# A change to a kernel

A Trainium2 kernel in raw Bass. Each change is traced through the code before it is run; then its result is given, and at the end why.

## The inputs

The reference program's inputs, by name, type and shape:

~~~text
r_dense_features: float32 [512, 128]
ids: int32 [512, 26]
tbl_0: float32 [1250, 128]
tbl_1: float32 [125000, 128]
tbl_2: float32 [12500, 128]
tbl_3: float32 [1000, 128]
tbl_4: float32 [1250, 128]
tbl_5: float32 [1250, 128]
tbl_6: float32 [1250, 128]
tbl_7: float32 [1250, 128]
tbl_8: float32 [1000, 128]
tbl_9: float32 [12500, 128]
tbl_10: float32 [1250, 128]
tbl_11: float32 [1250, 128]
tbl_12: float32 [12500, 128]
tbl_13: float32 [1250, 128]
tbl_14: float32 [1000, 128]
tbl_15: float32 [12500, 128]
tbl_16: float32 [1000, 128]
tbl_17: float32 [1250, 128]
tbl_18: float32 [12500, 128]
tbl_19: float32 [1000, 128]
tbl_20: float32 [12500, 128]
tbl_21: float32 [12500, 128]
tbl_22: float32 [1000, 128]
tbl_23: float32 [1000, 128]
tbl_24: float32 [1000, 128]
tbl_25: float32 [1000, 128]
W_top1: float32 [607, 512]
b_top1: float32 [512]
W_top2: float32 [512, 256]
b_top2: float32 [256]
W_top3: float32 [256, 1]
~~~

## The kernel

This version passes the check below.

~~~python
import concourse.bass as bass
from concourse import mybir
from contextlib import ExitStack
B, D = 512, 128
NTBL = 26
F = NTBL + 1
P = 128
NT = B // P
HID1, HID2 = 512, 256
NPAIR = F * (F - 1) // 2
NDIFF = (F - 1) // 2
FW = F + NDIFF
FROWS = 9
KT = F // FROWS
PK = FROWS * NDIFF
QUAD = 32
NQ = P // QUAD
HALF = QUAD // 2
GRP = 4
GROUPS = [(a, min(GRP, NTBL - a)) for a in range(0, NTBL, GRP)]
NG = len(GROUPS)
def pair_rows():
    rows = []
    for f in range(F):
        for d in range(1, NDIFF + 1):
            g = (f + d) % F
            lo, hi = min(f, g), max(f, g)
            rows.append(lo * F - lo * (lo + 1) // 2 + hi - lo - 1)
    return rows
def dlrm_tower(nc, ids, dense, tables, w1pairs, w1dense, b1, w2, b2, w3, out):
    fp32 = mybir.dt.float32
    i32 = mybir.dt.int32
    ALU = mybir.AluOpType
    ACT = mybir.ActivationFunctionType
    ctx = ExitStack()
    with ctx:
        def sb(name, shape, dt=fp32):
            return ctx.enter_context(nc.sbuf_tensor(name, shape, dt))
        def bank(name):
            return ctx.enter_context(nc.psum_tensor(name, [P, 512], fp32))
        def sem(name):
            return ctx.enter_context(nc.semaphore(name))
        gram_dram = nc.dram_tensor("gram_dram", [NT, F, FW, P], fp32, kind="Internal").ap()
        ids_sb = sb("ids_sb", [P, NT, NTBL], i32)
        dense_sb = sb("dense_sb", [P, NT, D])
        rows = sb("rows", [P, NT, NTBL, D])
        XT = sb("XT", [P, NT, P * F + QUAD - F])
        denseT = sb("denseT", [P, NT, P])
        gram = sb("gram", [P, 2, FW, QUAD])
        Z = sb("Z", [PK, NT, KT, P])
        w1p = sb("w1p", [PK, KT, HID1])
        w1d = sb("w1d", [P, 2, HID1])
        w1s = sb("w1s", [P, HID1])
        w2_sb = sb("w2_sb", [P, HID1 // P, HID2])
        w3_sb = sb("w3_sb", [P, HID2 // P])
        b1_sb = sb("b1_sb", [P, HID1 // P])
        b2_sb = sb("b2_sb", [P, HID2 // P])
        h1 = sb("h1", [P, 2, HID1 // P, P])
        h2 = sb("h2", [P, 2, HID2 // P, P])
        y_sb = sb("y_sb", [1, B])
        ident = sb("ident", [P, P])
        tp_bank = [bank("tp0"), bank("tp1")]
        gram_bank = [bank("gram0"), bank("gram1")]
        h1_bank = [bank("h1a"), bank("h1b")]
        h2_bank = bank("h2b")
        ids_in = sem("ids_in")
        dense_in = sem("dense_in")
        w1_in = sem("w1_in")
        w_in = sem("w_in")
        rows_in = [[sem(f"rows_in{t}_{j}") for j in range(NG)] for t in range(NT)]
        id_zero = sem("id_zero")
        ident_ready = sem("ident_ready")
        pad_ready = sem("pad_ready")
        w1s_ready = sem("w1s_ready")
        transposed = sem("transposed")
        xt_dve = sem("xt_dve")
        xt_act = sem("xt_act")
        gram_done = sem("gram_done")
        gram_dve = sem("gram_dve")
        gram_act = sem("gram_act")
        gram_out = [sem(f"gram_out{t}") for t in range(NT)]
        z_in = [sem(f"z_in{t}") for t in range(NT)]
        h1_done = sem("h1_done")
        h1_act = sem("h1_act")
        h1_dve = sem("h1_dve")
        h2_done = sem("h2_done")
        h2_act = sem("h2_act")
        y_done = sem("y_done")
        y_dve = sem("y_dve")
        out_done = sem("out_done")
        def fill(t, j):
            return 1 + t * NG + j
        def dve_fills(n):
            return (n + 1) // 2
        def act_fills(n):
            return n // 2
        def xt_view(t):
            return XT[:, t, 0:P * F].rearrange("d (s f) -> d f s", f=F)
        block = ctx.enter_context(nc.Block())
        @block.sync
        def _(sp):
            sp.dma_start(ids_sb[:, :, :], ids.rearrange("(t p) f -> p t f", p=P)).then_inc(ids_in, 16)
            sp.dma_start(dense_sb[:, :, :], dense.rearrange("(t p) d -> p t d", p=P)).then_inc(dense_in, 16)
            sp.dma_start(w1d[:, :, :], w1dense.rearrange("(a p) n -> p a n", p=P)).then_inc(w1_in, 16)
            sp.dma_start(w1p[:, :, :], w1pairs.rearrange("(k p) n -> p k n", p=PK)).then_inc(w_in, 16)
            sp.dma_start(w2_sb[:, :, :], w2.rearrange("(c p) n -> p c n", p=P)).then_inc(w_in, 16)
            sp.dma_start(b1_sb[:, :], b1).then_inc(w_in, 16)
            sp.dma_start(b2_sb[:, :], b2).then_inc(w_in, 16)
            sp.dma_start(w3_sb[:, :], w3).then_inc(w_in, 16)
            for t in range(NT):
                sp.wait_ge(gram_dve, t + 1)
                sp.wait_ge(gram_act, t + 1)
                for q in range(NQ):
                    sp.dma_start(gram_dram[t, :, :, q * QUAD:(q + 1) * QUAD],
                                 gram[q * QUAD:q * QUAD + F, t % 2, :, :]).then_inc(gram_out[t], 16)
                sp.wait_ge(gram_out[t], 16 * NQ)
                for k in range(KT):
                    f0 = k * FROWS
                    src = bass.AP(gram_dram.tensor, ((t * F + f0) * FW + f0 + 1) * P,
                                  [[(FW + 1) * P, FROWS], [P, NDIFF], [1, P]])
                    sp.dma_start(Z[:, t, k, :], src).then_inc(z_in[t], 16)
            sp.wait_ge(y_dve, NT)
            sp.dma_start(out, y_sb[:, :]).then_inc(out_done, 16)
            sp.wait_ge(out_done, 16)
        @block.gpsimd
        def _(pool):
            nc.gpsimd.memset(ident[:, :], 0.0).then_inc(id_zero, 1)
            pool.wait_ge(id_zero, 1)
            nc.gpsimd.affine_select(out=ident[:, :], in_=ident[:, :], compare_op=ALU.not_equal, fill=1.0,
                                    base=0, pattern=[[-1, P]], channel_multiplier=1).then_inc(ident_ready, 1)
            pool.wait_ge(ids_in, 16)
            for t in range(NT):
                for j, (a, n) in enumerate(GROUPS):
                    for f in range(a, a + n):
                        pool.indirect_dma_start(
                            rows[:, t, f, :], None, tables[f],
                            bass.IndirectOffsetOnAxis(ap=ids_sb[:, t, f:f + 1], axis=0)).then_inc(rows_in[t][j], 16)
        @block.tensor
        def _(pe):
            def transposes(t, j):
                n = fill(t, j)
                a, cnt = GROUPS[j]
                pe.wait_ge(rows_in[t][j], 16 * cnt)
                if n % 2 == 0:
                    pe.wait_ge(xt_dve, dve_fills(n))
                elif n > 1:
                    pe.wait_ge(xt_act, act_fills(n))
                for c in range(cnt):
                    last = nc.tensor.transpose(tp_bank[n % 2][:, c * P:(c + 1) * P], rows[:, t, a + c, :], ident[:, :])
                last.then_inc(transposed, 1)
            def grams(t):
                n = fill(t, NG)
                pe.wait_ge(xt_dve, dve_fills(n))
                pe.wait_ge(xt_act, act_fills(n))
                for h in range(2):
                    if t >= 1:
                        pe.wait_ge(gram_dve if h == 0 else gram_act, t)
                    for s in range(HALF):
                        for q in range(NQ):
                            p = QUAD * q + HALF * h + s
                            last = nc.tensor.matmul(
                                gram_bank[h][QUAD * q:QUAD * (q + 1), s * F:(s + 1) * F],
                                XT[:, t, p * F:p * F + QUAD], XT[:, t, p * F:(p + 1) * F], start=True, stop=True)
                    last.then_inc(gram_done, 1)
            def mlp(t):
                pe.wait_ge(z_in[t], 16 * KT)
                for m in range(HID1 // P):
                    if m % 2 == 0 and t >= 1:
                        pe.wait_ge(h1_act if m == 0 else h1_dve, t)
                    ps = h1_bank[m // 2][:, (m % 2) * P:(m % 2 + 1) * P]
                    nc.tensor.matmul(ps, w1s[:, m * P:(m + 1) * P], denseT[:, t, :], start=True, stop=False)
                    for k in range(KT):
                        last = nc.tensor.matmul(ps, w1p[:, k, m * P:(m + 1) * P], Z[:, t, k, :],
                                                start=False, stop=(k == KT - 1))
                    if m % 2:
                        last.then_inc(h1_done, 1)
                pe.wait_ge(h1_act, t + 1)
                pe.wait_ge(h1_dve, t + 1)
                if t >= 1:
                    pe.wait_ge(y_dve, t)
                for m in range(HID2 // P):
                    for k in range(HID1 // P):
                        last = nc.tensor.matmul(h2_bank[:, m * P:(m + 1) * P], w2_sb[:, k, m * P:(m + 1) * P],
                                                h1[:, t % 2, k, :], start=(k == 0), stop=(k == HID1 // P - 1))
                last.then_inc(h2_done, 1)
                pe.wait_ge(h2_act, t + 1)
                for k in range(HID2 // P):
                    last = nc.tensor.matmul(h2_bank[0:1, HID2:HID2 + P], w3_sb[:, k:k + 1], h2[:, t % 2, k, :],
                                            start=(k == 0), stop=(k == HID2 // P - 1))
                last.then_inc(y_done, 1)
            pe.wait_ge(ident_ready, 1)
            pe.wait_ge(dense_in, 16)
            for t in range(NT):
                last = nc.tensor.transpose(tp_bank[0][:, t * P:(t + 1) * P], dense_sb[:, t, :], ident[:, :])
            last.then_inc(transposed, 1)
            pe.wait_ge(pad_ready, 1)
            pe.wait_ge(w1s_ready, 1)
            pe.wait_ge(w_in, 16 * 5)
            for t in range(NT):
                for j in range(NG):
                    transposes(t, j)
                    if j == 2 and t >= 1:
                        mlp(t - 1)
                grams(t)
            mlp(NT - 1)
        @block.vector
        def _(dve):
            def empty_fill(t, j):
                n = fill(t, j)
                a, cnt = GROUPS[j]
                dve.wait_ge(transposed, n + 1)
                nc.vector.tensor_copy(xt_view(t)[:, 1 + a:1 + a + cnt, :],
                                      tp_bank[0][:, 0:cnt * P].rearrange("d (f s) -> d f s", f=cnt)).then_inc(xt_dve, 1)
            nc.vector.memset(XT[:, :, P * F:], 0.0).then_inc(pad_ready, 1)
            dve.wait_ge(transposed, 1)
            nc.vector.tensor_copy(XT[:, :, 0:P * F].rearrange("d t (s f) -> d t s f", f=F)[:, :, :, 0],
                                  tp_bank[0][:, :].rearrange("d (t s) -> d t s", t=NT))
            nc.vector.tensor_copy(denseT[:, :, :], tp_bank[0][:, :].rearrange("d (t s) -> d t s", t=NT)).then_inc(xt_dve, 1)
            dve.wait_ge(w1_in, 16)
            nc.vector.tensor_add(w1s[:, :], w1d[:, 0, :], w1d[:, 1, :]).then_inc(w1s_ready, 1)
            def h1_relu(t):
                dve.wait_ge(h1_done, 2 * t + 2)
                for m in (2, 3):
                    last = nc.vector.tensor_scalar(h1[:, t % 2, m, :], h1_bank[1][:, (m - 2) * P:(m - 1) * P],
                                                   b1_sb[:, m:m + 1], 0.0, ALU.add, ALU.max)
                last.then_inc(h1_dve, 1)
            def y_copy(t):
                dve.wait_ge(y_done, t + 1)
                nc.vector.tensor_copy(y_sb[0:1, t * P:(t + 1) * P], h2_bank[0:1, HID2:HID2 + P]).then_inc(y_dve, 1)
            dve.wait_ge(w_in, 16 * 5)
            for t in range(NT):
                for j in range(NG):
                    if fill(t, j) % 2 == 0:
                        empty_fill(t, j)
                    if j == 2 and t >= 1:
                        h1_relu(t - 1)
                        y_copy(t - 1)
                dve.wait_ge(gram_done, 2 * t + 1)
                if t >= 2:
                    dve.wait_ge(gram_out[t - 2], 16 * NQ)
                g = gram_bank[0][:, 0:HALF * F].rearrange("p (s g) -> p g s", g=F)
                nc.vector.tensor_copy(gram[:, t % 2, 0:F, 0:HALF], g)
                nc.vector.tensor_copy(gram[:, t % 2, F:FW, 0:HALF], g[:, 0:NDIFF, :]).then_inc(gram_dve, 1)
            h1_relu(NT - 1)
            y_copy(NT - 1)
        @block.scalar
        def _(act):
            def empty_fill(t, j):
                n = fill(t, j)
                a, cnt = GROUPS[j]
                act.wait_ge(transposed, n + 1)
                nc.scalar.copy(xt_view(t)[:, 1 + a:1 + a + cnt, :],
                               tp_bank[1][:, 0:cnt * P].rearrange("d (f s) -> d f s", f=cnt)).then_inc(xt_act, 1)
            def relus(t):
                act.wait_ge(h1_done, 2 * t + 1)
                for m in (0, 1):
                    last = nc.scalar.activation(h1[:, t % 2, m, :], h1_bank[0][:, m * P:(m + 1) * P], ACT.Relu,
                                                bias=b1_sb[:, m:m + 1])
                last.then_inc(h1_act, 1)
                act.wait_ge(h2_done, t + 1)
                for m in range(HID2 // P):
                    last = nc.scalar.activation(h2[:, t % 2, m, :], h2_bank[:, m * P:(m + 1) * P], ACT.Relu,
                                                bias=b2_sb[:, m:m + 1])
                last.then_inc(h2_act, 1)
            act.wait_ge(w_in, 16 * 5)
            for t in range(NT):
                for j in range(NG):
                    if fill(t, j) % 2:
                        empty_fill(t, j)
                    if j == 2 and t >= 1:
                        relus(t - 1)
                act.wait_ge(gram_done, 2 * t + 2)
                if t >= 2:
                    act.wait_ge(gram_out[t - 2], 16 * NQ)
                g = gram_bank[1][:, 0:HALF * F].rearrange("p (s g) -> p g s", g=F)
                nc.scalar.copy(gram[:, t % 2, 0:F, HALF:], g)
                nc.scalar.copy(gram[:, t % 2, F:FW, HALF:], g[:, 0:NDIFF, :]).then_inc(gram_act, 1)
            relus(NT - 1)
def kernel(**inputs):
    import numpy as np
    import concourse.bacc as bacc
    from concourse import mybir as mb
    from concourse.bass_utils import run_bass_kernel_spmd
    nc = bacc.Bacc("TRN2", target_bir_lowering=False, num_devices=1)
    w1 = np.asarray(inputs["W_top1"])
    laid = {
        "ids": np.asarray(inputs["ids"]),
        "dense": np.asarray(inputs["r_dense_features"]),
        "w1pairs": w1[D:D + NPAIR][pair_rows()],
        "w1dense": np.concatenate([w1[0:D], w1[D + NPAIR:]], axis=0),
        "b1": np.asarray(inputs["b_top1"]).reshape(HID1 // P, P).T,
        "w2": np.asarray(inputs["W_top2"]),
        "b2": np.asarray(inputs["b_top2"]).reshape(HID2 // P, P).T,
        "w3": np.asarray(inputs["W_top3"]).reshape(HID2 // P, P).T,
    }
    for f in range(NTBL):
        laid[f"tbl_{f}"] = np.asarray(inputs[f"tbl_{f}"])
    arrays, aps = {}, {}
    for name, a in laid.items():
        a = np.ascontiguousarray(a)
        arrays[f"in_{name}"] = a
        aps[name] = nc.dram_tensor(f"in_{name}", a.shape, mb.dt.from_np(a.dtype), kind="ExternalInput").ap()
    out = nc.dram_tensor("out_0", (1, B), mb.dt.float32, kind="ExternalOutput").ap()
    dlrm_tower(nc, aps["ids"], aps["dense"], [aps[f"tbl_{f}"] for f in range(NTBL)], aps["w1pairs"],
               aps["w1dense"], aps["b1"], aps["w2"], aps["b2"], aps["w3"], out)
    r = run_bass_kernel_spmd(nc, [arrays], core_ids=[0])
    return r.results[0]["out_0"].reshape(B, 1)
~~~

## The check

Each version is built for the chip and then run in the instruction-level simulator with its race detector on. The run must end, and the outputs must be finite and agree with the reference within bounds. A version can fail by a data race, a semaphore race, a deadlock, NaN or inf, wrong values, a read of memory that it has not written, or a refusal by the build. The simulator fills memory that was never written with NaN and refuses most reads of bytes that still belong to an earlier tile.

## Change 1, to the kernel above

~~~diff
--- before.py
+++ after.py
@@ -2,11 +2,24 @@
 from concourse import mybir
 from contextlib import ExitStack
 B, D = 512, 128
-NTBL = 26
+ROWS = [1250, 125000, 12500, 1000, 1250, 1250, 1250, 1250, 1000, 12500, 1250, 1250, 12500, 1250, 1000, 12500,
+        1000, 1250, 12500, 1000, 12500, 12500, 1000, 1000, 1000, 1000]
+NTBL = len(ROWS)
 F = NTBL + 1
 P = 128
 NT = B // P
+HOT = [f for f in range(NTBL) if ROWS[f] == min(ROWS)]
+COLD = [f for f in range(NTBL) if f not in HOT]
+ORDER = HOT + COLD
+NH, NC = len(HOT), len(COLD)
+HROWS = min(ROWS)
+HJ = 8
+HP = HROWS // HJ
+ACT_J = [6, 7]
+DVE_J = [j for j in range(HJ) if j not in ACT_J]
+PE_J = [0, 1, 6, 2, 3, 7, 4, 5]
 HID1, HID2 = 512, 256
+M1, M2 = HID1 // P, HID2 // P
 NPAIR = F * (F - 1) // 2
 NDIFF = (F - 1) // 2
 FW = F + NDIFF
@@ -15,20 +28,27 @@
 PK = FROWS * NDIFF
 QUAD = 32
 NQ = P // QUAD
-HALF = QUAD // 2
+SPB = 8
+NB = QUAD // SPB
 GRP = 4
-GROUPS = [(a, min(GRP, NTBL - a)) for a in range(0, NTBL, GRP)]
+GROUPS = [(a, min(GRP, NC - a)) for a in range(0, NC, GRP)]
 NG = len(GROUPS)
+FILLS = [(t, j) for t in range(NT) for j in range(NG)]
+W_LOADS = 5
+def due(o):
+    return max(0, (7 * o) // 5)
 def pair_rows():
+    place = [0] + [1 + t for t in ORDER]
     rows = []
     for f in range(F):
         for d in range(1, NDIFF + 1):
-            g = (f + d) % F
-            lo, hi = min(f, g), max(f, g)
+            a, b = place[f], place[(f + d) % F]
+            lo, hi = min(a, b), max(a, b)
             rows.append(lo * F - lo * (lo + 1) // 2 + hi - lo - 1)
     return rows
 def dlrm_tower(nc, ids, dense, tables, w1pairs, w1dense, b1, w2, b2, w3, out):
     fp32 = mybir.dt.float32
+    fp32r = mybir.dt.float32r
     i32 = mybir.dt.int32
     ALU = mybir.AluOpType
     ACT = mybir.ActivationFunctionType
@@ -42,42 +62,68 @@
             return ctx.enter_context(nc.semaphore(name))
         gram_dram = nc.dram_tensor("gram_dram", [NT, F, FW, P], fp32, kind="Internal").ap()
         ids_sb = sb("ids_sb", [P, NT, NTBL], i32)
+        ids_f = sb("ids_f", [P, NT, NH])
+        idsT = sb("idsT", [NH, B], fp32r)
         dense_sb = sb("dense_sb", [P, NT, D])
-        rows = sb("rows", [P, NT, NTBL, D])
-        XT = sb("XT", [P, NT, P * F + QUAD - F])
+        rows = sb("rows", [P, NT, NC, D])
+        XT = sb("XT", [P, NT, P, QUAD])
         denseT = sb("denseT", [P, NT, P])
-        gram = sb("gram", [P, 2, FW, QUAD])
+        table = sb("table", [HP, 2, HJ, D])
+        high = sb("high", [HP, 2, HJ, D], fp32r)
+        low = sb("low", [HP, 2, HJ, D], fp32r)
+        onehot = sb("onehot", [HP, HJ, B], fp32r)
+        dist = sb("dist", [HP, 2, B])
+        row_id = sb("row_id", [HP, HJ])
+        row_id_i = sb("row_id_i", [HP, HJ], i32)
+        minus_row_id = sb("minus_row_id", [HP, HJ])
+        gram = sb("gram", [P, 2, 2, FW, QUAD])
         Z = sb("Z", [PK, NT, KT, P])
         w1p = sb("w1p", [PK, KT, HID1])
         w1d = sb("w1d", [P, 2, HID1])
         w1s = sb("w1s", [P, HID1])
-        w2_sb = sb("w2_sb", [P, HID1 // P, HID2])
-        w3_sb = sb("w3_sb", [P, HID2 // P])
-        b1_sb = sb("b1_sb", [P, HID1 // P])
-        b2_sb = sb("b2_sb", [P, HID2 // P])
-        h1 = sb("h1", [P, 2, HID1 // P, P])
-        h2 = sb("h2", [P, 2, HID2 // P, P])
+        w2_sb = sb("w2_sb", [P, M1, HID2])
+        w3_sb = sb("w3_sb", [P, M2])
+        b1_sb = sb("b1_sb", [P, M1])
+        b2_sb = sb("b2_sb", [P, M2])
+        h1 = sb("h1", [P, M1, P])
+        h2 = sb("h2", [P, M2, P])
         y_sb = sb("y_sb", [1, B])
         ident = sb("ident", [P, P])
+        ident_r = sb("ident_r", [NH, NH], fp32r)
         tp_bank = [bank("tp0"), bank("tp1")]
         gram_bank = [bank("gram0"), bank("gram1")]
         h1_bank = [bank("h1a"), bank("h1b")]
         h2_bank = bank("h2b")
+        look_bank = gram_bank
+        bcast_bank = h1_bank
+        idsT_bank = h2_bank
         ids_in = sem("ids_in")
         dense_in = sem("dense_in")
+        table_in = [sem("table_in0"), sem("table_in1")]
         w1_in = sem("w1_in")
         w_in = sem("w_in")
         rows_in = [[sem(f"rows_in{t}_{j}") for j in range(NG)] for t in range(NT)]
         id_zero = sem("id_zero")
         ident_ready = sem("ident_ready")
+        iota_ready = sem("iota_ready")
+        row_id_ready = sem("row_id_ready")
+        ids_f_ready = sem("ids_f_ready")
+        idsT_ready = sem("idsT_ready")
+        idsT_used = sem("idsT_used")
         pad_ready = sem("pad_ready")
         w1s_ready = sem("w1s_ready")
+        high_ready = sem("high_ready")
+        low_ready = sem("low_ready")
+        bcast_ready = sem("bcast_ready")
+        dist_ready = sem("dist_ready")
+        hot_dve = sem("hot_dve")
+        hot_act = sem("hot_act")
+        hot_used = sem("hot_used")
+        look_out = sem("look_out")
         transposed = sem("transposed")
-        xt_dve = sem("xt_dve")
-        xt_act = sem("xt_act")
+        xt_in = sem("xt_in")
         gram_done = sem("gram_done")
-        gram_dve = sem("gram_dve")
-        gram_act = sem("gram_act")
+        gram_in = sem("gram_in")
         gram_out = [sem(f"gram_out{t}") for t in range(NT)]
         z_in = [sem(f"z_in{t}") for t in range(NT)]
         h1_done = sem("h1_done")
@@ -88,31 +134,34 @@
         y_done = sem("y_done")
         y_dve = sem("y_dve")
         out_done = sem("out_done")
-        def fill(t, j):
-            return 1 + t * NG + j
-        def dve_fills(n):
-            return (n + 1) // 2
-        def act_fills(n):
-            return n // 2
-        def xt_view(t):
-            return XT[:, t, 0:P * F].rearrange("d (s f) -> d f s", f=F)
+        def slots(t):
+            return XT[:, t, :, :].rearrange("d (r a) f -> d f a r", a=2)
         block = ctx.enter_context(nc.Block())
         @block.sync
         def _(sp):
+            def load_table(o):
+                if o >= 2:
+                    sp.wait_ge(low_ready, o - 1)
+                sp.dma_start(table[:, o % 2, :, :],
+                             tables[HOT[o]].rearrange("(p j) d -> p j d", j=HJ)).then_inc(table_in[o % 2], 16)
             sp.dma_start(ids_sb[:, :, :], ids.rearrange("(t p) f -> p t f", p=P)).then_inc(ids_in, 16)
+            load_table(0)
             sp.dma_start(dense_sb[:, :, :], dense.rearrange("(t p) d -> p t d", p=P)).then_inc(dense_in, 16)
+            load_table(1)
             sp.dma_start(w1d[:, :, :], w1dense.rearrange("(a p) n -> p a n", p=P)).then_inc(w1_in, 16)
             sp.dma_start(w1p[:, :, :], w1pairs.rearrange("(k p) n -> p k n", p=PK)).then_inc(w_in, 16)
             sp.dma_start(w2_sb[:, :, :], w2.rearrange("(c p) n -> p c n", p=P)).then_inc(w_in, 16)
             sp.dma_start(b1_sb[:, :], b1).then_inc(w_in, 16)
             sp.dma_start(b2_sb[:, :], b2).then_inc(w_in, 16)
             sp.dma_start(w3_sb[:, :], w3).then_inc(w_in, 16)
+            for o in range(2, NH):
+                load_table(o)
             for t in range(NT):
-                sp.wait_ge(gram_dve, t + 1)
-                sp.wait_ge(gram_act, t + 1)
+                sp.wait_ge(gram_in, NB * (t + 1))
                 for q in range(NQ):
-                    sp.dma_start(gram_dram[t, :, :, q * QUAD:(q + 1) * QUAD],
-                                 gram[q * QUAD:q * QUAD + F, t % 2, :, :]).then_inc(gram_out[t], 16)
+                    c = 64 * (q % 2) + QUAD * (q // 2)
+                    sp.dma_start(gram_dram[t, :, :, c:c + QUAD],
+                                 gram[q * QUAD:q * QUAD + F, t % 2, q % 2, :, :]).then_inc(gram_out[t], 16)
                 sp.wait_ge(gram_out[t], 16 * NQ)
                 for k in range(KT):
                     f0 = k * FROWS
@@ -125,46 +174,67 @@
         @block.gpsimd
         def _(pool):
             nc.gpsimd.memset(ident[:, :], 0.0).then_inc(id_zero, 1)
+            nc.gpsimd.iota(row_id_i[:, :], pattern=[[1, HJ]], base=0, channel_multiplier=HJ).then_inc(iota_ready, 1)
             pool.wait_ge(id_zero, 1)
             nc.gpsimd.affine_select(out=ident[:, :], in_=ident[:, :], compare_op=ALU.not_equal, fill=1.0,
                                     base=0, pattern=[[-1, P]], channel_multiplier=1).then_inc(ident_ready, 1)
             pool.wait_ge(ids_in, 16)
             for t in range(NT):
                 for j, (a, n) in enumerate(GROUPS):
-                    for f in range(a, a + n):
+                    for c in range(a, a + n):
                         pool.indirect_dma_start(
-                            rows[:, t, f, :], None, tables[f],
-                            bass.IndirectOffsetOnAxis(ap=ids_sb[:, t, f:f + 1], axis=0)).then_inc(rows_in[t][j], 16)
+                            rows[:, t, c, :], None, tables[COLD[c]],
+                            bass.IndirectOffsetOnAxis(ap=ids_sb[:, t, NH + c:NH + c + 1], axis=0)
+                        ).then_inc(rows_in[t][j], 16)
         @block.tensor
         def _(pe):
-            def transposes(t, j):
-                n = fill(t, j)
+            def transposes(n):
+                t, j = FILLS[n - 1]
                 a, cnt = GROUPS[j]
                 pe.wait_ge(rows_in[t][j], 16 * cnt)
-                if n % 2 == 0:
-                    pe.wait_ge(xt_dve, dve_fills(n))
-                elif n > 1:
-                    pe.wait_ge(xt_act, act_fills(n))
+                if n >= 2:
+                    pe.wait_ge(xt_in, n - 1)
                 for c in range(cnt):
                     last = nc.tensor.transpose(tp_bank[n % 2][:, c * P:(c + 1) * P], rows[:, t, a + c, :], ident[:, :])
                 last.then_inc(transposed, 1)
+            def broadcast_ids(o):
+                if o >= 2:
+                    pe.wait_ge(hot_dve, len(DVE_J) * (o - 1))
+                    pe.wait_ge(dist_ready, len(ACT_J) * (o - 1))
+                nc.tensor.matmul(bcast_bank[o % 2][0:HP, :], ident_r[:, o:o + 1].to_broadcast([NH, HP]), idsT[:, :],
+                                 start=True, stop=True).then_inc(bcast_ready, 1)
+            def lookup(o):
+                pe.wait_ge(low_ready, o + 1)
+                if o >= 2:
+                    pe.wait_ge(look_out, o - 1)
+                for i, j in enumerate(PE_J):
+                    if j in ACT_J:
+                        pe.wait_ge(hot_act, len(ACT_J) * o + ACT_J.index(j) + 1)
+                    else:
+                        pe.wait_ge(hot_dve, len(DVE_J) * o + DVE_J.index(j) + 1)
+                    nc.tensor.matmul(look_bank[o % 2][:, :], high[:, o % 2, j, :], onehot[:, j, :],
+                                     start=(i == 0), stop=False)
+                    last = nc.tensor.matmul(look_bank[o % 2][:, :], low[:, o % 2, j, :], onehot[:, j, :],
+                                            start=False, stop=(i == HJ - 1))
+                    last.then_inc(hot_used, 1)
             def grams(t):
-                n = fill(t, NG)
-                pe.wait_ge(xt_dve, dve_fills(n))
-                pe.wait_ge(xt_act, act_fills(n))
-                for h in range(2):
-                    if t >= 1:
-                        pe.wait_ge(gram_dve if h == 0 else gram_act, t)
-                    for s in range(HALF):
-                        for q in range(NQ):
-                            p = QUAD * q + HALF * h + s
+                pe.wait_ge(xt_in, 1 + (t + 1) * NG)
+                pe.wait_ge(look_out, NH)
+                for i in range(NB):
+                    n = NB * t + i
+                    if n >= 2:
+                        pe.wait_ge(gram_in, n - 1)
+                    for s in range(SPB):
+                        for b in range(2):
+                            slot = 2 * (QUAD * b + SPB * i + s)
                             last = nc.tensor.matmul(
-                                gram_bank[h][QUAD * q:QUAD * (q + 1), s * F:(s + 1) * F],
-                                XT[:, t, p * F:p * F + QUAD], XT[:, t, p * F:(p + 1) * F], start=True, stop=True)
+                                gram_bank[n % 2][64 * b:64 * (b + 1), s * 2 * F:(s + 1) * 2 * F],
+                                XT[:, t, slot:slot + 2, :].rearrange("d a f -> d (a f)"),
+                                XT[:, t, slot:slot + 2, 0:F], start=True, stop=True)
                     last.then_inc(gram_done, 1)
             def mlp(t):
                 pe.wait_ge(z_in[t], 16 * KT)
-                for m in range(HID1 // P):
+                for m in range(M1):
                     if m % 2 == 0 and t >= 1:
                         pe.wait_ge(h1_act if m == 0 else h1_dve, t)
                     ps = h1_bank[m // 2][:, (m % 2) * P:(m % 2 + 1) * P]
@@ -178,104 +248,184 @@
                 pe.wait_ge(h1_dve, t + 1)
                 if t >= 1:
                     pe.wait_ge(y_dve, t)
-                for m in range(HID2 // P):
-                    for k in range(HID1 // P):
+                for m in range(M2):
+                    for k in range(M1):
                         last = nc.tensor.matmul(h2_bank[:, m * P:(m + 1) * P], w2_sb[:, k, m * P:(m + 1) * P],
-                                                h1[:, t % 2, k, :], start=(k == 0), stop=(k == HID1 // P - 1))
+                                                h1[:, k, :], start=(k == 0), stop=(k == M1 - 1))
                 last.then_inc(h2_done, 1)
                 pe.wait_ge(h2_act, t + 1)
-                for k in range(HID2 // P):
-                    last = nc.tensor.matmul(h2_bank[0:1, HID2:HID2 + P], w3_sb[:, k:k + 1], h2[:, t % 2, k, :],
-                                            start=(k == 0), stop=(k == HID2 // P - 1))
+                for k in range(M2):
+                    last = nc.tensor.matmul(h2_bank[0:1, HID2:HID2 + P], w3_sb[:, k:k + 1], h2[:, k, :],
+                                            start=(k == 0), stop=(k == M2 - 1))
                 last.then_inc(y_done, 1)
             pe.wait_ge(ident_ready, 1)
+            pe.wait_ge(ids_f_ready, 1)
+            for t in range(NT):
+                last = nc.tensor.transpose(idsT_bank[0:NH, t * P:(t + 1) * P], ids_f[:, t, :], ident[:, :])
+            last.then_inc(idsT_ready, 1)
+            pe.wait_ge(idsT_used, 1)
+            broadcast_ids(0)
             pe.wait_ge(dense_in, 16)
             for t in range(NT):
                 last = nc.tensor.transpose(tp_bank[0][:, t * P:(t + 1) * P], dense_sb[:, t, :], ident[:, :])
             last.then_inc(transposed, 1)
+            for o in range(NH):
+                if o + 1 < NH:
+                    broadcast_ids(o + 1)
+                lookup(o)
+                for n in range(due(o - 1), due(o)):
+                    transposes(1 + n)
             pe.wait_ge(pad_ready, 1)
             pe.wait_ge(w1s_ready, 1)
-            pe.wait_ge(w_in, 16 * 5)
-            for t in range(NT):
-                for j in range(NG):
-                    transposes(t, j)
-                    if j == 2 and t >= 1:
-                        mlp(t - 1)
-                grams(t)
-            mlp(NT - 1)
+            pe.wait_ge(w_in, 16 * W_LOADS)
+            grams(0)
+            grams(1)
+            for n in range(due(NH - 1), 3 * NG):
+                transposes(1 + n)
+            grams(2)
+            mlp(0)
+            transposes(1 + 3 * NG)
+            transposes(2 + 3 * NG)
+            mlp(1)
+            for n in range(3 * NG + 2, 4 * NG):
+                transposes(1 + n)
+            grams(3)
+            mlp(2)
+            mlp(3)
         @block.vector
         def _(dve):
-            def empty_fill(t, j):
-                n = fill(t, j)
-                a, cnt = GROUPS[j]
-                dve.wait_ge(transposed, n + 1)
-                nc.vector.tensor_copy(xt_view(t)[:, 1 + a:1 + a + cnt, :],
-                                      tp_bank[0][:, 0:cnt * P].rearrange("d (f s) -> d f s", f=cnt)).then_inc(xt_dve, 1)
-            nc.vector.memset(XT[:, :, P * F:], 0.0).then_inc(pad_ready, 1)
-            dve.wait_ge(transposed, 1)
-            nc.vector.tensor_copy(XT[:, :, 0:P * F].rearrange("d t (s f) -> d t s f", f=F)[:, :, :, 0],
-                                  tp_bank[0][:, :].rearrange("d (t s) -> d t s", t=NT))
-            nc.vector.tensor_copy(denseT[:, :, :], tp_bank[0][:, :].rearrange("d (t s) -> d t s", t=NT)).then_inc(xt_dve, 1)
-            dve.wait_ge(w1_in, 16)
-            nc.vector.tensor_add(w1s[:, :], w1d[:, 0, :], w1d[:, 1, :]).then_inc(w1s_ready, 1)
-            def h1_relu(t):
+            def lower_part(o):
+                dve.wait_ge(high_ready, o + 1)
+                nc.vector.tensor_tensor(low[:, o % 2, :, :], table[:, o % 2, :, :],
+                                        high[:, o % 2, :, :].bitcast(fp32), ALU.subtract).then_inc(low_ready, 1)
+            def compare(o):
+                dve.wait_ge(bcast_ready, o + 1)
+                for j in DVE_J:
+                    if o >= 1:
+                        dve.wait_ge(hot_used, HJ * (o - 1) + PE_J.index(j) + 1)
+                    nc.vector.tensor_scalar(onehot[:, j, :], bcast_bank[o % 2][0:HP, :], row_id[:, j:j + 1], None,
+                                            ALU.is_equal).then_inc(hot_dve, 1)
+            def empty_grams(t):
+                if t >= 2:
+                    dve.wait_ge(gram_out[t - 2], 16 * NQ)
+                for i in range(NB):
+                    n = NB * t + i
+                    dve.wait_ge(gram_done, n + 1)
+                    for a in range(2):
+                        g = gram_bank[n % 2][:, 0:SPB * 2 * F].rearrange("p (s a g) -> p a g s", a=2, g=F)[:, a]
+                        dst = gram[:, t % 2, a, :, i * SPB:(i + 1) * SPB]
+                        nc.vector.tensor_copy(dst[:, 0:F, :], g)
+                        last = nc.vector.tensor_copy(dst[:, F:FW, :], g[:, 0:NDIFF, :])
+                    last.then_inc(gram_in, 1)
+            def relu_half(t):
                 dve.wait_ge(h1_done, 2 * t + 2)
                 for m in (2, 3):
-                    last = nc.vector.tensor_scalar(h1[:, t % 2, m, :], h1_bank[1][:, (m - 2) * P:(m - 1) * P],
+                    last = nc.vector.tensor_scalar(h1[:, m, :], h1_bank[1][:, (m - 2) * P:(m - 1) * P],
                                                    b1_sb[:, m:m + 1], 0.0, ALU.add, ALU.max)
                 last.then_inc(h1_dve, 1)
             def y_copy(t):
                 dve.wait_ge(y_done, t + 1)
                 nc.vector.tensor_copy(y_sb[0:1, t * P:(t + 1) * P], h2_bank[0:1, HID2:HID2 + P]).then_inc(y_dve, 1)
-            dve.wait_ge(w_in, 16 * 5)
-            for t in range(NT):
-                for j in range(NG):
-                    if fill(t, j) % 2 == 0:
-                        empty_fill(t, j)
-                    if j == 2 and t >= 1:
-                        h1_relu(t - 1)
-                        y_copy(t - 1)
-                dve.wait_ge(gram_done, 2 * t + 1)
-                if t >= 2:
-                    dve.wait_ge(gram_out[t - 2], 16 * NQ)
-                g = gram_bank[0][:, 0:HALF * F].rearrange("p (s g) -> p g s", g=F)
-                nc.vector.tensor_copy(gram[:, t % 2, 0:F, 0:HALF], g)
-                nc.vector.tensor_copy(gram[:, t % 2, F:FW, 0:HALF], g[:, 0:NDIFF, :]).then_inc(gram_dve, 1)
-            h1_relu(NT - 1)
-            y_copy(NT - 1)
+            dve.wait_ge(iota_ready, 1)
+            nc.vector.tensor_copy(row_id[:, :], row_id_i[:, :]).then_inc(row_id_ready, 1)
+            dve.wait_ge(row_id_ready, 1)
+            nc.vector.tensor_scalar(minus_row_id[:, :], row_id[:, :], -1.0, None, ALU.mult).then_inc(row_id_ready, 1)
+            dve.wait_ge(ident_ready, 1)
+            nc.vector.tensor_copy(ident_r[:, :], ident[0:NH, 0:NH])
+            dve.wait_ge(ids_in, 16)
+            nc.vector.tensor_copy(ids_f[:, :, :], ids_sb[:, :, 0:NH]).then_inc(ids_f_ready, 1)
+            dve.wait_ge(idsT_ready, 1)
+            nc.vector.tensor_copy(idsT[:, :], idsT_bank[0:NH, :]).then_inc(idsT_used, 1)
+            nc.vector.memset(XT[:, :, :, F:].rearrange("d t p f -> d (t p) f"), 0.0).then_inc(pad_ready, 1)
+            lower_part(0)
+            for o in range(NH):
+                compare(o)
+                if o + 1 < NH:
+                    lower_part(o + 1)
+            dve.wait_ge(w1_in, 16)
+            nc.vector.tensor_add(w1s[:, :], w1d[:, 0, :], w1d[:, 1, :]).then_inc(w1s_ready, 1)
+            dve.wait_ge(w_in, 16 * W_LOADS)
+            empty_grams(0)
+            empty_grams(1)
+            empty_grams(2)
+            relu_half(0)
+            y_copy(0)
+            relu_half(1)
+            y_copy(1)
+            empty_grams(3)
+            relu_half(2)
+            y_copy(2)
+            relu_half(3)
+            y_copy(3)
         @block.scalar
         def _(act):
-            def empty_fill(t, j):
-                n = fill(t, j)
+            def empty_fill(n):
+                t, j = FILLS[n - 1]
                 a, cnt = GROUPS[j]
                 act.wait_ge(transposed, n + 1)
-                nc.scalar.copy(xt_view(t)[:, 1 + a:1 + a + cnt, :],
-                               tp_bank[1][:, 0:cnt * P].rearrange("d (f s) -> d f s", f=cnt)).then_inc(xt_act, 1)
+                f = 1 + NH + a
+                nc.scalar.copy(slots(t)[:, f:f + cnt],
+                               tp_bank[n % 2][:, 0:cnt * P].rearrange("d (f a r) -> d f a r", f=cnt, a=2)).then_inc(xt_in, 1)
+            def higher_part(o):
+                act.wait_ge(table_in[o % 2], 16 * (o // 2 + 1))
+                if o >= 2:
+                    act.wait_ge(hot_used, HJ * (o - 1))
+                nc.scalar.copy(high[:, o % 2, :, :], table[:, o % 2, :, :]).then_inc(high_ready, 1)
+            def compare(o):
+                act.wait_ge(bcast_ready, o + 1)
+                for i, j in enumerate(ACT_J):
+                    n = len(ACT_J) * o + i
+                    nc.scalar.activation(dist[:, i, :], bcast_bank[o % 2][0:HP, :], ACT.Abs,
+                                         bias=minus_row_id[:, j:j + 1]).then_inc(dist_ready, 1)
+                for i, j in enumerate(ACT_J):
+                    n = len(ACT_J) * o + i
+                    act.wait_ge(dist_ready, n + 1)
+                    if o >= 1:
+                        act.wait_ge(hot_used, HJ * (o - 1) + PE_J.index(j) + 1)
+                    nc.scalar.activation(onehot[:, j, :], dist[:, i, :], ACT.Relu, bias=1.0,
+                                         scale=-1.0).then_inc(hot_act, 1)
+            def empty_lookup(o):
+                act.wait_ge(hot_used, HJ * (o + 1))
+                nc.scalar.copy(XT[:, :, :, 1 + o].rearrange("d t (r a) -> d t a r", a=2),
+                               look_bank[o % 2][:, :].rearrange("d (t a r) -> d t a r", t=NT, a=2)).then_inc(look_out, 1)
             def relus(t):
                 act.wait_ge(h1_done, 2 * t + 1)
                 for m in (0, 1):
-                    last = nc.scalar.activation(h1[:, t % 2, m, :], h1_bank[0][:, m * P:(m + 1) * P], ACT.Relu,
+                    last = nc.scalar.activation(h1[:, m, :], h1_bank[0][:, m * P:(m + 1) * P], ACT.Relu,
                                                 bias=b1_sb[:, m:m + 1])
                 last.then_inc(h1_act, 1)
                 act.wait_ge(h2_done, t + 1)
-                for m in range(HID2 // P):
-                    last = nc.scalar.activation(h2[:, t % 2, m, :], h2_bank[:, m * P:(m + 1) * P], ACT.Relu,
+                for m in range(M2):
+                    last = nc.scalar.activation(h2[:, m, :], h2_bank[:, m * P:(m + 1) * P], ACT.Relu,
                                                 bias=b2_sb[:, m:m + 1])
                 last.then_inc(h2_act, 1)
-            act.wait_ge(w_in, 16 * 5)
-            for t in range(NT):
-                for j in range(NG):
-                    if fill(t, j) % 2:
-                        empty_fill(t, j)
-                    if j == 2 and t >= 1:
-                        relus(t - 1)
-                act.wait_ge(gram_done, 2 * t + 2)
-                if t >= 2:
-                    act.wait_ge(gram_out[t - 2], 16 * NQ)
-                g = gram_bank[1][:, 0:HALF * F].rearrange("p (s g) -> p g s", g=F)
-                nc.scalar.copy(gram[:, t % 2, 0:F, HALF:], g)
-                nc.scalar.copy(gram[:, t % 2, F:FW, HALF:], g[:, 0:NDIFF, :]).then_inc(gram_act, 1)
-            relus(NT - 1)
+            higher_part(0)
+            act.wait_ge(row_id_ready, 2)
+            for o in range(NH):
+                compare(o)
+                if o == 0:
+                    act.wait_ge(transposed, 1)
+                    src = tp_bank[0][:, :].rearrange("d (t a r) -> d t a r", t=NT, a=2)
+                    nc.scalar.copy(XT[:, :, :, 0].rearrange("d t (r a) -> d t a r", a=2), src)
+                    nc.scalar.copy(denseT[:, :, :], tp_bank[0][:, :].rearrange("d (t s) -> d t s", t=NT)).then_inc(xt_in, 1)
+                if o + 1 < NH:
+                    higher_part(o + 1)
+                if o >= 1:
+                    empty_lookup(o - 1)
+                    for n in range(due(o - 2), due(o - 1)):
+                        empty_fill(1 + n)
+            empty_lookup(NH - 1)
+            for n in range(due(NH - 2), 3 * NG):
+                empty_fill(1 + n)
+            act.wait_ge(w_in, 16 * W_LOADS)
+            relus(0)
+            empty_fill(1 + 3 * NG)
+            empty_fill(2 + 3 * NG)
+            relus(1)
+            for n in range(3 * NG + 2, 4 * NG):
+                empty_fill(1 + n)
+            relus(2)
+            relus(3)
 def kernel(**inputs):
     import numpy as np
     import concourse.bacc as bacc
@@ -284,14 +434,14 @@
     nc = bacc.Bacc("TRN2", target_bir_lowering=False, num_devices=1)
     w1 = np.asarray(inputs["W_top1"])
     laid = {
-        "ids": np.asarray(inputs["ids"]),
+        "ids": np.asarray(inputs["ids"])[:, ORDER],
         "dense": np.asarray(inputs["r_dense_features"]),
         "w1pairs": w1[D:D + NPAIR][pair_rows()],
         "w1dense": np.concatenate([w1[0:D], w1[D + NPAIR:]], axis=0),
-        "b1": np.asarray(inputs["b_top1"]).reshape(HID1 // P, P).T,
+        "b1": np.asarray(inputs["b_top1"]).reshape(M1, P).T,
         "w2": np.asarray(inputs["W_top2"]),
-        "b2": np.asarray(inputs["b_top2"]).reshape(HID2 // P, P).T,
-        "w3": np.asarray(inputs["W_top3"]).reshape(HID2 // P, P).T,
+        "b2": np.asarray(inputs["b_top2"]).reshape(M2, P).T,
+        "w3": np.asarray(inputs["W_top3"]).reshape(M2, P).T,
     }
     for f in range(NTBL):
         laid[f"tbl_{f}"] = np.asarray(inputs[f"tbl_{f}"])
~~~

### Trace

1. Hunks in order.
- Constants: HOT, COLD, ORDER, HP, PE_J, SPB, NB, GROUPS, `due`; `pair_rows` uses `place`.
- Buffers: XT becomes [P, NT, P, QUAD]; rows shrinks; table, high, low, onehot, dist, ids_f, idsT and ident_r are new; gram gains an axis; h1 and h2 lose theirs. `look_bank`, `bcast_bank` and `idsT_bank` alias gram, h1 and h2 banks.
- Semaphores: xt_in and gram_in replace engine pairs; table_in, hot_*, look_out, dist_ready and others are new.
- SP: table loads and a new gram column order. Pool: iota, cold gathers.
- PE: broadcast, lookup, paired grams, new order. DVE: compare, lower_part, all gram emptying. ACT: high parts, all fills, lookup emptying.
- Host: ids columns and layout names.

2. Constants. Rows of 1000 are tables 3, 8, 14, 16, 19, 22, 23, 24, 25, so NH = 9 and NC = 17. GROUPS starts at 0, 4, 8, 12, 16, the last with one table; NG = 5, 20 fills. HP = 125. `due(0..8)` = 0, 1, 2, 4, 5, 7, 8, 9, 11.

3. Space, bytes per partition: rows 34816, XT 65536, onehot 16384, gram 20480, table/high/low 24576, dist 4096, Z and w1p 12288, w1d/w1s 6144, w2 4096, idsT/dense/denseT/y 8192, h1/h2 3072, the rest about 1.2 KiB. The sum is about 200900 against roughly 212992 usable, so it fits. PSUM still has seven banks.

4. Does the lookup select the right row? iota gives 8p + j, and the table is loaded with `"(p j) d -> p j d"`, so partition p slot j holds that row. Broadcast multiplies a column of ident_r, repeated to [9, 125], by idsT [9, 512], giving id o on 125 partitions. DVE compares for equality; ACT forms Relu(1 - |id - row|), which is 1 only at equality for integers. IDs below 1000 need ten significant bits. high + low recovers the table nearly in full. Values hold.

5. Sample order. Both `slots` and `empty_lookup` put sample 64a + r in slot 2r + a. Gram slot is 2(32b + 8i + s), so output quadrant q = 2b + a and the valid columns are those with the same a. SP stores quadrant q from `gram[..., q % 2, ...]` to c = 64(q%2) + 32(q//2), which is 64a + 32b. The last, q = 3, gives 96. Columns used are 8*54 = 432, within a bank. `place` and `ids[:, ORDER]` use the same feature order. Indices close.

6. Unwritten bytes? lhsT includes pad columns 27..31, written by the XT memset and guarded by pad_ready. Columns 1..9 come from lookups (look_out 9), column 0 from ACT (first xt_in), columns 10..26 from fills. grams(t) waits `1 + (t + 1) * NG`: 6, 11, 16, 21. The gram copy reads 128 partitions, and b = 0, 1 with 64 rows each write all of them.

7. Table slots. load_table(2) waits low_ready 1, after high(0) and low(0) finish reading slot 0. Its increment on table_in[0] follows ACT's wait for 16, so two loads never share a count. load 8 waits 7. high(2) waits hot_used 8, lookup(0) complete. low(2) has no such wait directly; does it overwrite data still read? It waits high_ready 3, which follows ACT's hot_used wait, so it is ordered.

8. onehot. DVE compare(1), j = 2, waits hot_used 4; PE_J is 0, 1, 6, 2, so the fourth increment is that slot's low matmul. ACT j = 6 waits 3 and j = 7 waits 6. At o = 8 the counts are 56 plus those. PE reads wait hot_act or hot_dve in each engine's own order. The two-buffer broadcast waits hot_dve 6(o-1) and dist_ready 2(o-1), covering both readers.

9. RAW on one engine. dist is read after dist_ready n + 1; row_id waits row_id_ready 1; ACT waits 2 for minus_row_id. ident_r has no increment of its own, but the later DVE ids_f increment covers it. The next compare rewrites dist after the Relu that reads it, on one strict FIFO. Closed.

10. Deadlock over the early loop. PE at o = 3 makes fills 3 and 4, needing xt_in 2 and 3. ACT o = 2 empties fill 1 and ACT o = 3 empties fill 2. ACT o = 3 needs bcast_ready 4 and hot_used up to 24, both from PE o = 2. In general ACT o depends on PE through o - 1, and `due` rises by at most 2. At o = 8, fill 11 needs xt_in 10, meaning fill 9, which ACT empties at o = 8. No cycle.

11. Tail. grams(0) and grams(1) need 11 xt_in; PE made 11 fills and ACT empties 10..15 next. PE makes 12..15, grams(2), mlp(0); DVE runs empty_grams(0..2), then relu_half(0), y_copy(0). gram_out[0] comes from SP on gram_in 4. Fills 16 and 17 follow relus(0); fill 20 needs xt_in 19, fill 18. empty_grams(3) follows y_copy(1). All orders agree.

12. h1 and h2 single. relus(t + 1) waits h1_done of tile t + 1, whose matmuls follow mlp(t)'s reads in PE order; h2 likewise via h2_done. Gram banks wait gram_in n - 1, which is batch n - 2 emptied. Aliases: grams wait look_out 9; mlp(0) follows lookup(8), whose hot_dve 54 and hot_act 18 finish all bcast reads; idsT_used guards idsT_bank.

13. Do two engines touch a bank together? DVE compare and ACT Abs both wait bcast_ready o + 1 and both read `bcast_bank[o % 2][0:HP, :]`, with no order between them. "PSUM — Partial Sum Buffer" of the Trainium skill says ScalarE and VectorE reads of one bank and quadrant at the same time collide, reads included. This is a real hazard on silicon. As a race between accesses, neither writes, and PE's rewrite waits both; a detector fails it only if it counts read against read. This stays open.

14. Legality. PE writes only PSUM; Pool touches only SBUF; every matmul pair has matching dtypes (fp32r pairs, fp32 grams); fp32r operands are written as fp32r by DVE or ACT. The low subtraction bitcasts high to fp32. M = 125 broadcast and the stride-zero lhsT are uncommon; the Trainium skill does not say they are refused. Output starts 0 and 64 fit column strips.

15. Weighing. Values, counts and order hold. The riskiest access is the unordered DVE/ACT read pair on bcast_bank, which a bank-conflict check could flag; its bytes stay stable through the hot_dve and dist_ready waits. A pass is the more likely forecast, with that conflict the leading alternative.

Verdict before the run: it passes the check (chance of passing: 70 in 100).

### Result

The version failed with a data race.

~~~text
PsumBankConflict: PSUM bank conflict (core 0): Activation READ(h1a) and the earlier DVE READ(h1a) both use PSUM bank 4, partitions 0-31, and nothing orders them: the earlier instruction is DVE instruction #13 and engine Activation is only synchronized with DVE instructions through #5.
Prior Instruction I-1135 : DVE TensorScalarPtr out=[dt.float32r@onehot_set+2560:[[4096, 125], [1, 512]]] in=[dt.float32@h1a_set:[[512, 125], [1, 512]], dt.float32@row_id_set+5:[[8, 125], [1, 1]]] op0=AluOpType.is_equal reverse0=False op1=AluOpType.bypass reverse1=False apply_transpose=False is_tensor_scalar_addr=False is_scalar_tensor_tensor=False is_tensor_tensor_scan=False negate_second_output=False  update:S[hot_dve]++1
Current Instruction I-1367 : ACT Activation wait:S[bcast_ready]>=1 out=[dt.float32@dist_set:[[1024, 125], [1, 512]]] in=[dt.float32@h1a_set:[[512, 125], [1, 512]], dt.float32@minus_row_id_set+6:[[8, 125], [1, 1]], 1, 0] func=ActivationFunctionType.Abs  update:S[dist_ready]++1
~~~

## Trying a fix

Step 13 found it: DVE #13 reads h1a for `onehot` slot 5 while ACT's Abs waits only `bcast_ready` 1, known to follow DVE #5. While the two read the same bank, one reader must wait for the other; DVE waiting on `dist_ready` adds no dependence on `hot_used` to Abs.

~~~diff
--- before.py
+++ after.py
@@ -301,4 +301,5 @@
             def compare(o):
                 dve.wait_ge(bcast_ready, o + 1)
+                dve.wait_ge(dist_ready, len(ACT_J) * (o + 1))
                 for j in DVE_J:
                     if o >= 1:
~~~

Both Abs reads of round o finish before DVE reads that bank, and round o + 2 rewrites it only after `hot_dve` and `dist_ready` cover round o. The new wait could deadlock, but ACT reaches Abs(o) needing only `lookup(o - 2)`, its fills and `broadcast_ids(o)`, none of which needs DVE's compare(o). Counts end at 18. The remaining risk is a second fault hidden behind the first, in same-engine reuse of `dist` or in fp32r operands. Chance of passing: 82 in 100.

The patched version failed with a data race.

~~~text
RaceCondition: Single-core race (core 0)
WRITE(dist) without proper synchronization with prior op READ(dist) which is Activation instruction #4, but this WRITE is only synchronized with Activation instructions through #3.
Prior Instruction I-1379 : ACT Activation wait:S[dist_ready]>=1 out=[dt.float32r@onehot_set+3072:[[4096, 125], [1, 512]]] in=[dt.float32@dist_set:[[1024, 125], [1, 512]], 1, -1, 0] func=ActivationFunctionType.Relu  update:S[hot_act]++1
Current Instruction I-1388 : ACT Activation wait:S[bcast_ready]>=2 out=[dt.float32@dist_set:[[1024, 125], [1, 512]]] in=[dt.float32@h1b_set:[[512, 125], [1, 512]], dt.float32@minus_row_id_set+6:[[8, 125], [1, 1]], 1, 0] func=ActivationFunctionType.Abs  update:S[dist_ready]++1
~~~

### A second try, on top of the first

The first fault is gone: the new message names no bank conflict, but a race on `dist` that it hid. In round 0 ACT's #2 and #3 are the Abs pair and #4 the first Relu, reading `dist[:, 0, :]` into `onehot` slot 6, if #1 is the copy in `higher_part(0)`. Round 1's first Abs overwrites `dist[:, 0, :]`. Its engine last waited `dist_ready` 2, which vouches only through #3; issue order does not cover the Relu. Single-buffered `dist` in the change's new `compare` set this off. The Abs pair needs the previous round's Relus complete. They increment `hot_act`, so a wait for `len(ACT_J) * o` counts them all and leaves no increment uncounted. Slots of `onehot`, `high` and `low` are already released through `hot_used`, so no other rewrite needs this.

~~~diff
--- before.py
+++ after.py
@@ -375,4 +375,6 @@
             def compare(o):
                 act.wait_ge(bcast_ready, o + 1)
+                if o >= 1:
+                    act.wait_ge(hot_act, len(ACT_J) * o)
                 for i, j in enumerate(ACT_J):
                     n = len(ACT_J) * o + i
~~~

Before round o exactly 2o Relus have been issued, so `hot_act` reaches 2o without any later ACT instruction, and both slots of `dist` are free when Abs writes. Those Relus need only lookup(o - 1)'s predecessors: they wait `hot_used` for lookup(o - 2), so no cycle forms with DVE's wait on `dist_ready`. The risk left is another fault further on, in the tail, the paired grams or the fp32r bounds, which neither run reached. Chance of passing: 83 in 100.

The patched version passed the check.

The patched version passed, so each reported fault is gone; it was not run on a chip. Both waits cure. They give up DVE's overlap with the `Abs` pair, and slot 0's overlap with the second Relu, since `len(ACT_J) * o - 1` would free slot 0. ACT could have waited on `hot_dve` instead. The first forecast's "needing only" is false: ACT passes `table_in` in `higher_part(o)` first.

## Why change 1 failed

The deciding rule is on the page "PSUM — Partial Sum Buffer" of the Trainium skill: two engines in one bank and quadrant at once collide, reads included. Before the change each bank had one reading engine, except `h2_bank`, whose ACT and DVE reads were ordered through PE by `h2_act` and `y_done` within a tile and by `y_dve` and `h2_done` from one tile to the next.

The second rule: the check wants an engine's read known to be complete before that engine overwrites the bytes. A wait on an earlier instruction does not vouch for a later one.

A chip would be harmed if the bank reads overlap: the PSUM page measured ScalarE-read with VectorE-read giving `PSUM_COLLISION`, status 1004 and mostly wrong data.

The trace in hindsight. Step 13 found the exact pair and cited the right rule, then left it open: "a detector fails it only if it counts read against read". Step 15 ranked it below a pass because its "bytes stay stable". No one writes the bank while it is read, so that much is true; that stable bytes excuse the pair was assumed. The two `bcast_ready` waits with no wait between the engines showed it before the run, on every trip.

Step 9 closed the reuse of `dist` too readily. Its read after write is awaited through `dist_ready`, but the next `Abs` overwriting what a Relu reads was closed on "one strict FIFO" alone. The second run reported that pair as a race, and the patched version with a `hot_act` wait passed. Whether a chip would go wrong there no run shows; the Trainium skill's VectorE page measures the lack of a fence for read-after-write.

Step 12 checked PE's rewrite against the bank's readers, not the readers against each other. The space sum and the fill counts recount correctly.

To carry over. When one PE result in PSUM feeds both VectorE and ScalarE, check that something orders the two readers or that they read different banks or different quadrants. Stable bytes do not excuse an unordered pair of reads in one bank and quadrant. When one engine reuses a buffer, look for a wait that covers its last read, not only its last write.
